# A change to a kernel

A Trainium2 kernel in raw Bass. Each change is traced through the code before it is run; then its result is given, and at the end why.

## The inputs

From the reference program:

~~~python
kernel_name = 'mk_gnn_preln_d1_gnn_r8_615f7c'
~~~

The reference program's inputs, by name, type and shape:

~~~text
x: float32 [1250, 768]
src: int32 [20000]
dst: int32 [20000]
edge_type_34: int32 [20000]
L0_gnn_W_rel: float32 [34, 768, 768]
L0_gnn_W_root: float32 [768, 768]
L0_gnn_b_rgcn: float32 [768]
L0_gnn_W_gcn: float32 [768, 768]
L0_gnn_b_gcn: float32 [768]
~~~

## The kernel

This version passes the check below. Parts that the changes do not touch are left out, as marked.

~~~python
import concourse.bass as bass
from concourse import mybir
from contextlib import ExitStack
def relational_gnn_kernel(
    nc: bass.Bass,
    x: bass.AP,
    src: bass.AP,
    dst: bass.AP,
    edge_type: bass.AP,
    W_rel: bass.AP,
    W_root: bass.AP,
    b_rgcn: bass.AP,
# ... lines 13 to 15 left out
):
    f32, f32r, f16, i32 = mybir.dt.float32, mybir.dt.float32r, mybir.dt.float16, mybir.dt.int32
    ALU = mybir.AluOpType
    ACT = mybir.ActivationFunctionType
    AX = mybir.AxisListType
    P = 128
    N, D = x.shape
    E = src.shape[0]
    R = W_rel.shape[0]
    ND, NB = 125, 10
    WIDE = 112
    PARTS = ((0, WIDE), (WIDE, ND))
    EP, ET = 125, 160
# ... lines 29 to 31 left out
    KC = D // P
    HALF = D // 2
    BANK = 512
    G = R + NB
    MSG_TILES = (E + R * P) // P
    U = 6
    AGG_TILES = -(-((E + NB * (P - 1)) // P) // U) * U
    TW = 192
    assert MSG_TILES % 2 == 0 and max(MSG_TILES, AGG_TILES) < TW
    assert MSG_TILES * P + ET < 1 << 15
    LAYERS = R + 2
# ... lines 43 to 47 left out
    SURE_PAIRS = ET // 2
    assert 2 * SURE_PAIRS <= MSG_TILES and ET % 2 == 0 and (MSG_TILES - 2 * SURE_PAIRS) % NB == 0
    AGG_GROUPS = AGG_TILES // U
# ... lines 51 to 57 stand in the diff
        return ap.rearrange("(b d) f -> d b f", b=NB)
    def weights(ap):
        return ap.rearrange("(c p) n -> p c n", c=KC)
    with ExitStack() as ctx:
        def sb(name, shape, dt):
            return ctx.enter_context(nc.sbuf_tensor(name, shape, dt))
        def sem(name):
            return ctx.enter_context(nc.semaphore(name))
        ring_at = -(-nc.sbuf_base // 32) * 32
        sb("ring_memory", [P, 5 * WN], f32)
        free_at = [ring_at + 8 * WN]
        def placed(name, shape, dt, size):
            here = free_at[0]
            free_at[0] += -(-size // 32) * 32
            assert free_at[0] <= ring_at + 16 * WN
            return nc.alloc_sbuf_tensor_at(name, shape, dt, offset=here)
# ... lines 74 to 80 stand in the diff
        alo = [sb(f"a_lo{u}", [P, KC, P], f32r) for u in range(2)]
# ... lines 82 to 88 stand in the diff
        dinv = sb("dinv", [ND, NB], f32)
        degree = sb("degree_kept", [ND, NB], f32)
        ident = sb("identity", [P, P], f32)
        iota_i = sb("iota_i", [P, R * NB], i32)
        iota_f = sb("iota_f", [P, TW], f32)
        iota_h = sb("iota_h", [P, R * NB], f16)
        part_i = sb("part_i", [P, 1], i32)
        part_f = sb("part_f", [P, 1], f32)
        invbuf = [sb(f"invbuf{u}", [P, 1], f32) for u in range(2)]
        selector = [sb(f"selector{u}", [P, P], f32) for u in range(3)]
        psT = [ctx.enter_context(nc.psum_tensor(f"psT{u}", [P, 2 * BANK], f32)) for u in range(2)]
        psY = [ctx.enter_context(nc.psum_tensor(f"psY{u}", [P, 2 * BANK], f32)) for u in range(2)]
        def tview(u, m):
            return psT[u][:, 0:D].rearrange("p (c m) -> p c m", c=KC)[:, :, 0:m]
# ... lines 103 to 106 left out
        def agg_psum(n):
            bank = (psY[0], psY[1], psT[0])[n]
            return bank[0:ND, :].rearrange("p (h n) -> p h n", h=2)[:, :, 0:HALF]
        def halves(ap):
            return ap.rearrange("p (h n) -> p h n", h=2)
# ... lines 112 to 118 stand in the diff
        s_dp1, s_dist, s_hotd = sem("dst_numbers_ready"), sem("distances_ready"), sem("dst_in_block_onehots_ready")
        s_wload, s_whi, s_wlo = sem("w_loaded"), sem("w_hi_ready"), sem("w_lo_ready")
        s_dT, s_dhi, s_dlo = sem("dense_transposed"), sem("dense_hi"), sem("dense_lo")
        s_dprod, s_dev = sem("dense_product"), sem("dense_evacuated")
        s_sm_in, s_sm = sem("small_operand"), sem("small_product")
        s_hot, s_tab = sem("onehots_ready"), sem("onehots_used")
        s_hot2, s_tab2 = sem("dst_onehots_ready"), sem("dst_onehots_used")
        s_tables2 = sem("dst_tables_ready")
# ... lines 127 to 142 stand in the diff
        s_self = sem("start_sums_ready")
        prep = ctx.enter_context(ExitStack())
        def tmp(name, shape, dt):
            return prep.enter_context(nc.sbuf_tensor(name, shape, dt))
        edges_i = placed("edges_i", [EP, 3, ET], i32, 12 * ET)
        src_f, dst_f, rel_f, blk_f, dp1_f, cell_f = (
# ... lines 149 to 153 left out
        pos_f = placed("pos_f", [EP, 2, ET], f32, 8 * ET)
        pos_i = placed("pos_i", [EP, 2, ET], i32, 8 * ET)
        DEEP = COLS // 2
        distance = rows[1][0:EP, :].bitcast(f16)[:, 0:DEEP * P].rearrange("p (k n) -> p k n", k=DEEP)
# ... lines 158 to 164 stand in the diff
        savec = tmp("first_column", [EP, G], f32)
        tri = tmp("tri", [P, P], f32)
        ones = tmp("ones", [P, P], f32)
# ... lines 168 to 172 left out
        sums = tmp("small_products", [1, 2, TW + 2 + NB], f32)
        upto = tmp("blocks_up_to", [G, NB], f32)
        tri_t = tmp("tri_tiles", [G, G], f32)
        cmpt = tmp("starts_compared", [G, 2, TW], f32)
        rel_t = tmp("rel_of_tile", [P, TW], f32)
# ... lines 178 to 184 stand in the diff
        oh_m1 = [placed(f"oh_m1{u}", [EP, MSG_TILES], f32, 4 * MSG_TILES) for u in range(DEEP)]
# ... lines 186 to 195 stand in the diff
            return isinstance(j, int) and j == 0
        def every_pair(eng, pair, between=None):
            pair(0)
# ... lines 199 to 206 left out
        def layer_of(eng, t):
            word = eng.value_load(ctrl[0:1, LAYER, bass.ds(t, 1)], min_val=0, max_val=4 * R - 1)
            return word // 4, (word // 2) % 2, word % 2
        def tiles_done(eng):
            return eng.value_load(ctrl[0:1, TOTAL, 0:1], min_val=2 * SURE_PAIRS, max_val=MSG_TILES)
        def later_groups(eng, group):
            with eng.Fori(1, SURE_GROUPS) as j:
                group(j)
            total = dst_tiles_done(eng)
            with eng.Fori(SURE_GROUPS, AGG_GROUPS) as j:
                with eng.If(U * j < total):
                    group(j)
        def dst_tiles_done(eng):
            return eng.value_load(ctrl[0:1, TOTAL, 1:2], min_val=U * SURE_GROUPS, max_val=AGG_TILES)
        def tiles_to_end(eng, b):
            if b == NB - 1:
                return dst_tiles_done(eng)
            return eng.value_load(ctrl[0:1, END, b:b + 1], min_val=1, max_val=AGG_TILES)
        @block.sync
        def _(sp):
            for n, a in enumerate((src, dst, edge_type)):
                sp.dma_start(edges_i[:, n, :], a.rearrange("(p t) -> p t", p=EP)).then_inc(s_edges, 16)
            for lo, hi in PARTS:
                sp.dma_start(xt[lo:hi, :, :], nodes(x)[lo:hi, :, :]).then_inc(s_x, 16)
# ... lines 231 to 237 stand in the diff
                sp.dma_start(wraw[:, :, :],
                             W_rel[bass.ds(r, 1), :, :].rearrange("o (c p) n -> p (o c) n", c=KC)
                             ).then_inc(s_wload, 16)
# ... lines 241 to 259 stand in the diff
                    sp.dma_start(xw_dram[b * ND + lo:b * ND + hi, :], acc[lo:hi, b, :]).then_inc(s_xwst, 16)
            for b in range(NB):
                sp.wait_ge(s_fin, b + 1)
                for lo, hi in PARTS:
                    sp.dma_start(out[b * ND + lo:b * ND + hi, :], acc[lo:hi, b, :]).then_inc(s_out, 16)
            sp.wait_ge(s_out, 32 * NB)
        @block.gpsimd
        def _(pool):
            nc.gpsimd.iota(iota_i[:, :], [[1, R * NB]], base=0, channel_multiplier=0).then_inc(s_iota, 1)
            nc.gpsimd.iota(part_i[:, :], [[0, 1]], base=0, channel_multiplier=1).then_inc(s_iota, 1)
            nc.gpsimd.memset(selector[0][:, :], 0.0).then_inc(s_zero, 1)
            for n in range(2):
                cs = slice(n * KC // 2, (n + 1) * KC // 2)
# ... lines 273 to 282 stand in the diff
            pool.wait_ge(s_hst, 32 * NB)
            def gather_h(t, u):
                nc.gpsimd.indirect_dma_start(
                    rows[u][:, :], None, h_dram,
                    bass.IndirectOffsetOnAxis(idx_src[:, t:t + 1], 0)).then_inc(s_rows[u], 16)
            def gather_inverse(t, u):
# ... lines 289 to 339 stand in the diff
                for n in range(2):
                    cs = slice(n * KC // 2, (n + 1) * KC // 2)
                    nc.scalar.copy(dest(cs), wraw[:, cs, :]).then_inc(s_whi, 1)
            def distances(g):
                if not (isinstance(g, int) and g == 0):
                    act.wait_ge(s_hotd, g)
                for k in range(DEEP):
                    last = nc.scalar.activation(distance[:, k, :], iota_h[0:EP, 1:P + 1], ACT.Abs,
                                                bias=dp1_f[:, bass.ds(g * DEEP + k, 1)], scale=-1.0)
                last.then_inc(s_dist, 1)
            def in_block_onehots(g, half):
                act.wait_ge(s_dist, g + 1)
                nc.scalar.activation(oh_d[:, half, :, :], distance[:, :, :], ACT.Relu,
                                     bias=ones[0:EP, 0:1], scale=-1.0).then_inc(s_hotd, 1)
# ... lines 354 to 406 left out
            act.wait_ge(s_tab, ET)
            split_hi(lambda cs: wr[:, 1, 0, cs, :])
            act.wait_ge(s_ctrl, 1)
            def tile_hi(t, u):
                act.wait_ge(s_T, t + 1)
                nc.scalar.copy(ahi[u][:, :, :], tview(0, P)).then_inc(s_hi, 1)
            def split_next_hi(t, very_first):
                rel, slot, first = layer_of(act, t)
                with act.If(first == 1):
                    if not very_first:
# ... lines 417 to 438 stand in the diff
                act.dma_start(inv_dram.rearrange("(b d r) o -> d b (r o)", b=NB, r=R)[lo:hi, :, :],
                              inv[lo:hi, :, :]).then_inc(s_invst, 16)
# ... lines 441 to 447 stand in the diff
                nc.scalar.activation(halves(acc[:, b, :]), yview(b % 2, ND), ACT.Copy,
                                     scale=dinv[:, b:b + 1]).then_inc(s_xw, 1)
            for b in range(NB):
                act.wait_ge(s_dT, NB + b + 1)
                if b >= 2:
                    act.wait_ge(s_dprod, NB + b - 1)
                nc.scalar.copy(ahi[b % 2][:, :, 0:ND], tview(1, ND)).then_inc(s_dhi, 1)
                if b:
                    gcn_out(b - 1)
# ... lines 457 to 465 stand in the diff
            V = nc.vector
            def step(ins):
                chain[0] += 1
                ins.then_inc(s_dve, 1)
                dve.wait_ge(s_dve, chain[0])
# ... lines 471 to 475 left out
                step(V.tensor_tensor(y, root, t, ALU.mult))
            dve.wait_ge(s_iota, 2)
            V.tensor_copy(part_f[:, :], part_i[:, :])
# ... lines 479 to 486 stand in the diff
            V.tensor_scalar(mcol[:, 5:6], part_f[:, :], float(R), None, ALU.is_ge)
            step(V.tensor_scalar(ident[:, :], iota_f[:, 0:P], part_f[:, 0:1], None, ALU.is_equal))
            V.tensor_scalar(masks[:, 0, :], ones[0:G, :], mcol[0:G, 0:1], mcol[0:G, 1:2], ALU.mult, ALU.mult)
# ... lines 490 to 492 left out
            def split_lo(dest, layer2):
                for n in range(2):
                    cs = slice(n * KC // 2, (n + 1) * KC // 2)
                    dve.wait_ge(s_whi, layer2 + (n + 1))
                    if not isinstance(layer2, int):
                        dve.sem_inc(s_passed)
                    V.tensor_tensor(dest(1, cs), wraw[:, cs, :], dest(0, cs).bitcast(f32),
                                    ALU.subtract).then_inc(s_wlo, 1)
# ... lines 501 to 505 left out
            def node_block():
                step(V.tensor_scalar(pos_i[:, 0, :], dst_f[:, :], float(RECIPROCAL), None, ALU.mult))
                step(V.tensor_scalar(pos_i[:, 0, :], pos_i[:, 0, :], 20, None, ALU.arith_shift_right))
                step(V.tensor_copy(blk_f[:, :], pos_i[:, 0, :]))
                step(V.scalar_tensor_tensor(dp1_f[:, :], blk_f[:, :], -float(ND), dst_f[:, :],
# ... lines 511 to 517 stand in the diff
                dve.wait_ge(s_dhi, b + 1)
                u = b if isinstance(b, int) and b < EARLY else 0
                V.tensor_tensor(alo[u][:, :, 0:ND], tview(0, ND), ahi[u][:, :, 0:ND].bitcast(f32),
                                ALU.subtract).then_inc(s_dlo, 1)
# ... lines 522 to 527 left out
            def totals():
                part, width = hot, ET
                part3 = scan[:, :].rearrange("p (g t) -> p g t", g=G)
                while width % 2 == 0 and width > ET // 8:
# ... lines 532 to 534 left out
                    part = part3
# ... lines 536 to 592 left out
            step(V.tensor_scalar(pos_i[:, :, :], pos_f[:, :, :], -1.0, None, ALU.add))
            step(V.tensor_scalar(lo_i, pos_i[:, :, :], P - 1, None, ALU.bitwise_and))
# ... lines 595 to 608 stand in the diff
            V.tensor_scalar(cmpt[:, 1, :], iota_f[0:G, :], ncol[:, 3:4], None,
                            ALU.is_equal).then_inc(s_sm_in, 1)
            def onehots(c, u):
                def col(a):
# ... lines 613 to 616 left out
                V.tensor_scalar(oh_c[u][:, :], iota_h[0:EP, :], col(cell_f[:, :]), None,
                                ALU.is_equal).then_inc(s_hot, 1)
# ... lines 619 to 624 left out
            V.tensor_copy(sums[0:1, 1, :], psY[1][0:1, BANK:BANK + TW + 2 + NB]).then_inc(s_sums, 1)
            def dst_onehots(c, u):
# ... lines 627 to 633 stand in the diff
            def root_block(b, peeled):
                for i in range(COLS):
# ... lines 636 to 658 left out
            step(V.tensor_scalar(tots[0:1, 0:AGG_GROUPS], tots[0:1, 0:AGG_GROUPS], sums[0:1, 1, TW + 1:TW + 2],
                                 None, ALU.is_lt))
# ... lines 661 to 676 stand in the diff
                V.tensor_tensor(alo[u][:, :, :], tview(0, P), ahi[u][:, :, :].bitcast(f32),
                                ALU.subtract).then_inc(s_lo, 1)
# ... lines 679 to 682 left out
                             .rearrange("p o c n -> p (o c) n"), 2 * rel + 4)
            columns = [True]
# ... lines 685 to 747 stand in the diff
                                ALU.subtract).then_inc(s_dlo, 1)
                if b >= 2:
                    sums_start(b - 2)
# ... lines 751 to 757 stand in the diff
            def transpose_block(source, u):
                for c in range(KC):
                    last = nc.tensor.transpose(tview(u, ND)[:, c, :], source[:, c * P:(c + 1) * P],
                                               ident[0:ND, 0:ND])
                last.then_inc(s_dT, 1)
            def product(a, m, w_hi, w_lo, bank, hs=(0, 1)):
                for h in hs:
                    o = bank[0:m, h * BANK:h * BANK + HALF]
                    for c in range(KC):
                        hi, lo = ahi[a][:, c, 0:m], alo[a][:, c, 0:m]
                        mm(o, hi, w_hi(c, h), start=(c == 0), stop=False)
                        mm(o, hi, w_lo(c, h), start=False, stop=False)
                        last = mm(o, lo, w_hi(c, h), start=False, stop=(c == KC - 1))
                return last
# ... lines 772 to 808 left out
            def root_block(b, peeled):
# ... lines 810 to 812 left out
                for i in range(COLS):
# ... lines 814 to 820 left out
                    if i == 12:
                        product(0, ND, static_w(0, 0), static_w(0, 1), psY[0], (1,)).then_inc(s_dprod, 1)
            pe.wait_ge(s_dev, EARLY)
            root_block(EARLY, True)
            with pe.Fori(EARLY + 1, NB) as b:
# ... lines 826 to 850 stand in the diff
                    if columns[0]:
# ... lines 852 to 892 stand in the diff
def kernel(**inputs):
    import numpy as _np
# ... lines 895 to 903 left out
    for i, (shape, dtype) in enumerate(_OUTS):
# ... lines 905 to 910 left out
~~~

## The check

Each version is built for the chip and then run in the instruction-level simulator with its race detector on. The run must end, and the outputs must be finite and agree with the reference within bounds. A version can fail by a data race, a semaphore race, a deadlock, NaN or inf, wrong values, a read of memory that it has not written, or a refusal by the build. The simulator fills memory that was never written with NaN and refuses most reads of bytes that still belong to an earlier tile.

## Change 1, to the kernel above

~~~diff
--- before.py
+++ after.py
@@ -51,7 +51,7 @@
     SURE_GROUPS = -(-E // (U * P))
     LAYER, BLK, TOTAL, END = range(4)
     h_dram = nc.dram_tensor("h_rows", (N, D), f32, kind="Internal").ap()
-    msg_dram = nc.dram_tensor("message_rows", (MSG_TILES * P, D), f32, kind="Internal").ap()
+    sum_dram = nc.dram_tensor("node_sums", (N + P, D), f32, kind="Internal").ap()
     inv_dram = nc.dram_tensor("inverse_counts", (N * R, 1), f32, kind="Internal").ap()
     xw_dram = nc.dram_tensor("xw_rows", (N, D), f32, kind="Internal").ap()
     def nodes(ap):
@@ -74,7 +74,12 @@
         wr = nc.alloc_sbuf_tensor_at("w_ring", [P, 2, 2, KC, D], f32r, offset=ring_at)
         wraw = nc.alloc_sbuf_tensor_at("w_raw", [P, KC, D], f32, offset=ring_at + 16 * WN)
         rows6 = wraw
-        xt = sb("x_nodes", [ND, NB, D], f32)
+        xt_at = -(-nc.sbuf_base // 32) * 32
+        sb("x_memory", [P, NB * D], f32)
+        xt = nc.alloc_sbuf_tensor_at("x_nodes", [ND, NB, D], f32, offset=xt_at)
+        rhi, rlo = ([nc.alloc_sbuf_tensor_at(f"rows_{name}{u}", [P, D], f32r, offset=xt_at + 4 * D * (2 * u + n))
+                     for u in range(2)] for n, name in enumerate(("hi", "lo")))
+        xe = nc.alloc_sbuf_tensor_at("x_at_end", [ND, NB, D], f32, offset=ring_at)
         acc = sb("acc", [ND, NB, D], f32)
         rows = [sb(f"h_gathered{u}", [P, D], f32) for u in range(2)]
         ahi = [sb(f"a_hi{u}", [P, KC, P], f32r) for u in range(2)]
@@ -82,7 +87,23 @@
         ysb = [sb(f"y_out{u}", [P, D], f32) for u in range(2)]
         idx_src = sb("idx_src", [P, TW], i32)
         idx_cell = sb("idx_cell", [P, TW], i32)
-        idx_msg = sb("idx_msg", [P, TW], i32)
+        late_at = [xt_at + 16 * D]
+        def after_x(name, shape, dt, size):
+            here = late_at[0]
+            late_at[0] += -(-size // 32) * 32
+            assert late_at[0] <= xt_at + 4 * NB * D
+            return nc.alloc_sbuf_tensor_at(name, shape, dt, offset=here)
+        dst1, into, apart, again, repeated = (
+            after_x(name, [P, TW], f32, 4 * TW) for name in ("row_dst_plus_1", "row_dst", "spare_row_less_dst",
+                                                              "row_is_spare", "repeated"))
+        sum_row = [sb(f"sum_row{u}", [P, 1], i32) for u in range(2)]
+        same = [after_x(f"same_dst{u}", [P, P], f32r, 4 * P) for u in range(2)]
+        earlier = sb("earlier_rows", [P, P], f32)
+        diag = [sb(f"dst_diagonal{u}", [P, P], f16) for u in range(2)]
+        ident_h = sb("identity_h", [P, P], f16)
+        ones_h = sb("ones_h", [P, P], f16)
+        repeats = after_x("repeats", [P, P], f32, 4 * P)
+        spare_row = sb("spare_row", [P, 1], f32)
         idx_xw = sb("idx_xw", [P, TW], i32)
         dloc = sb("dst_local", [P, TW], f32)
         ctrl = sb("ctrl", [1, 4, TW], i32)
@@ -112,7 +133,7 @@
         s_edges, s_x, s_bias = sem("edges_loaded"), sem("x_loaded"), sem("bias_loaded")
         s_iota = sem("iota_made")
         s_dve = sem("vector_step")
-        s_zero, s_fill = sem("zero_rows_made"), sem("zero_rows_stored")
+        s_zero, s_spare = sem("zero_rows_made"), sem("spare_rows_stored")
         s_stats, s_std, s_norm = sem("stats_ready"), sem("std_ready"), sem("norm_ready")
         s_h, s_hst = sem("h_ready"), sem("h_stored")
         s_pos, s_sums, s_ctrl = sem("places_ready"), sem("small_products_copied"), sem("control_table_ready")
@@ -127,16 +148,18 @@
         s_inv, s_invst = sem("inverse_ready"), sem("inverse_stored")
         s_deg, s_sdeg = sem("degree_ready"), sem("sqrt_degree_ready")
         s_tables = sem("tables_ready")
-        s_xb, s_rb = sem("x_plus_bias"), sem("root_plus_bias")
+        s_rb = sem("root_plus_bias")
         s_rows = [sem(f"rows_gathered{u}") for u in range(2)]
         s_invg = [sem(f"inverse_gathered{u}") for u in range(2)]
         s_T, s_hi, s_lo = sem("tile_transposed"), sem("tile_hi"), sem("tile_lo")
         s_prod, s_evac = sem("tile_product"), sem("tile_evacuated")
-        s_yst = [sem(f"messages_stored{u}") for u in range(2)]
-        s_g6 = [[sem(f"agg{ph}_gathered{u}") for u in range(U)] for ph in range(2)]
-        s_sel = [sem(f"agg{ph}_selector") for ph in range(2)]
-        s_ap = [sem(f"agg{ph}_product") for ph in range(2)]
-        s_aa = [sem(f"agg{ph}_added") for ph in range(2)]
+        s_rhi, s_rlo = sem("rows_hi"), sem("rows_lo")
+        s_diag, s_bc, s_same = sem("dst_diagonal"), sem("dst_broadcast"), sem("same_dst_ready")
+        s_dup, s_again, s_sidx = sem("repeated_rows_counted"), sem("repeated_rows_known"), sem("sum_row_ready")
+        s_sc, s_rootst, s_accl = sem("messages_added"), sem("root_stored"), sem("sums_loaded")
+        s_xe, s_bg, s_xeb = sem("x_loaded_again"), sem("gcn_bias_loaded"), sem("x_plus_gcn_bias")
+        s_g6 = [sem(f"agg_gathered{u}") for u in range(U)]
+        s_sel, s_ap, s_aa = sem("agg_selector"), sem("agg_product"), sem("agg_added")
         s_passed = sem("waits_passed")
         s_xw, s_xwst = sem("xw_ready"), sem("xw_stored")
         s_fin, s_out = sem("out_ready"), sem("out_stored")
@@ -158,7 +181,7 @@
         lo_i = pos_f[:, :, :].bitcast(i32)
         lo_f = tmp("lo_f", [EP, 2, ET], f32)
         hi_f = tmp("hi_f", [EP, 2, ET], f32)
-        edge_v = tmp("edge_values", [EP, 3, ET], f32)
+        edge_v = tmp("edge_values", [EP, 2, ET], f32)
         tot = tmp("totals", [EP, G], f32)
         tots = tmp("totals_scan", [EP, G], f32)
         delta = tmp("delta", [EP, G], f32)
@@ -178,7 +201,7 @@
         stats = tmp("bn_stats", [ND, 2, 6], f32)
         mv = tmp("mean_var", [ND, NB, 2], f32)
         nrm = tmp("norm", [ND, 3, NB], f32)
-        brow, bgcn = ysb[0][0:ND, :], ysb[1][0:ND, :]
+        brow, bgcn = ysb[0][0:ND, :], rows[0][0:ND, :]
         free_at[0] = scan_at
         oh_d = placed("dst_onehots", [EP, 2, DEEP, P], f16, 4 * DEEP * P)
         oh_lo1 = [placed(f"oh_lo1{u}", [EP, P], f32, 4 * P) for u in range(DEEP)]
@@ -186,10 +209,10 @@
         oh_c = [placed(f"oh_c{u}", [EP, NB * R], f16, 2 * NB * R) for u in range(DEEP)]
         assert free_at[0] <= pos_at
         oh_lo2 = [tmp(f"oh_lo2{u}", [EP, P], f16) for u in range(2)]
-        oh_m2 = [tmp(f"oh_m2{u}", [EP, 3, AGG_TILES], f16) for u in range(2)]
-        word = tmp("table_words", [P, 5, TW], i32)
-        cnt = tmp("cell_counts", [ND, NB, R], f32)
-        inv = tmp("inverse", [ND, NB, R], f32)
+        oh_m2 = [tmp(f"oh_m2{u}", [EP, 2, AGG_TILES], f16) for u in range(2)]
+        word = after_x("table_words", [P, 3, TW], i32, 12 * TW)
+        cnt = after_x("cell_counts", [ND, NB, R], f32, 4 * NB * R)
+        inv = after_x("inverse", [ND, NB, R], f32, 4 * NB * R)
         deg = tmp("degree", [ND, 3, NB], f32)
         block = ctx.enter_context(nc.Block())
         def first_pair(j):
@@ -231,7 +254,6 @@
             sp.dma_start(wraw[:, :, :], weights(W_root)).then_inc(s_wload, 16)
             for lo, hi in PARTS:
                 sp.dma_start(brow[lo:hi, :], b_rgcn.partition_broadcast(hi - lo)).then_inc(s_bias, 16)
-                sp.dma_start(bgcn[lo:hi, :], b_gcn.partition_broadcast(hi - lo)).then_inc(s_bias, 16)
             def load_relation(r):
                 sp.wait_ge(s_wlo, 2 * r + 2)
                 sp.wait_ge(s_whi, 2 * r + 2)
@@ -241,19 +263,27 @@
             sp.wait_ge(s_hst, 32 * EARLY)
             load_relation(0)
             sp.wait_ge(s_zero, 1)
-            part = (MSG_TILES - 2 * SURE_PAIRS) // NB * P
-            spare = part * D // (P * P)
-            for b in range(NB):
-                sp.wait_ge(s_hst, 32 * (b + 1))
-                at = 2 * SURE_PAIRS * P + b * part
-                sp.dma_start(msg_dram[at:at + part, :].rearrange("r (k d) -> (r k) d", d=P)
-                             .rearrange("(n p) d -> p n d", p=P),
-                             selector[0][:, :].unsqueeze(1).broadcast_to((P, spare, P))).then_inc(s_fill, 16)
+            sp.dma_start(sum_dram[N:N + P, :].rearrange("p (k d) -> p k d", d=P),
+                         selector[0][:, :].unsqueeze(1).broadcast_to((P, KC, P))).then_inc(s_spare, 16)
+            for b in range(NB):
+                sp.wait_ge(s_rb, b + 1)
+                for lo, hi in PARTS:
+                    sp.dma_start(sum_dram[b * ND + lo:b * ND + hi, :], acc[lo:hi, b, :]).then_inc(s_rootst, 16)
             with sp.Fori(1, R) as r:
                 load_relation(r)
             sp.wait_ge(s_wlo, 2 * R + 2)
             sp.wait_ge(s_whi, 2 * R + 2)
             sp.dma_start(wraw[:, :, :], weights(W_gcn)).then_inc(s_wload, 16)
+            sp.wait_ge(s_sc, tiles_done(sp) * 16)
+            sp.sem_inc(s_passed)
+            for b in range(NB):
+                for lo, hi in PARTS:
+                    sp.dma_start(acc[lo:hi, b, :], sum_dram[b * ND + lo:b * ND + hi, :]).then_inc(s_accl, 16)
+            for lo, hi in PARTS:
+                sp.dma_start(bgcn[lo:hi, :], b_gcn.partition_broadcast(hi - lo)).then_inc(s_bg, 16)
+            sp.wait_ge(s_dT, NB + 1)
+            for lo, hi in PARTS:
+                sp.dma_start(xe[lo:hi, :, :], nodes(x)[lo:hi, :, :]).then_inc(s_xe, 16)
             for b in range(NB):
                 sp.wait_ge(s_xw, b + 1)
                 for lo, hi in PARTS:
@@ -273,10 +303,8 @@
                 pool.wait_ge(s_whi, n + 1)
                 nc.gpsimd.tensor_tensor(wr[:, 0, 1, cs, :], wraw[:, cs, :], wr[:, 0, 0, cs, :].bitcast(f32),
                                         ALU.subtract).then_inc(s_wlo, 1)
-            pool.wait_ge(s_bias, 64)
-            for b in range(NB):
-                pool.wait_ge(s_h, b + 1)
-                nc.gpsimd.tensor_tensor(xt[:, b, :], xt[:, b, :], bgcn, ALU.add).then_inc(s_xb, 1)
+            pool.wait_ge(s_bias, 32)
+            for b in range(NB):
                 pool.wait_ge(s_dev, b + 1)
                 nc.gpsimd.tensor_tensor(acc[:, b, :], acc[:, b, :], brow, ALU.add).then_inc(s_rb, 1)
             pool.wait_ge(s_tables, 1)
@@ -289,51 +317,66 @@
                 nc.gpsimd.indirect_dma_start(
                     invbuf[u][:, :], None, inv_dram,
                     bass.IndirectOffsetOnAxis(idx_cell[:, t:t + 1], 0)).then_inc(s_invg[u], 16)
+            def add_messages(u):
+                nc.gpsimd.indirect_dma_start(
+                    sum_dram, bass.IndirectOffsetOnAxis(sum_row[u][:, 0:1], 0), ysb[u][:, :], None,
+                    compute_op=ALU.add).then_inc(s_sc, 16)
             def pair(j):
                 for u in range(2):
-                    pool.wait_ge(s_T, 2 * j + (u + 1))
-                    gather_h(2 * j + (u + 2), u)
-                    if not first_pair(j):
-                        pool.wait_ge(s_evac, 2 * j + (u - 1))
-                    gather_inverse(2 * j + u, u)
+                    t = 2 * j + u
+                    pool.wait_ge(s_rlo, t + 1)
+                    gather_h(t + 2, u)
+                    if t >= 2:
+                        pool.wait_ge(s_evac, t - 1)
+                    gather_inverse(t, u)
+                    if t >= 1:
+                        pool.wait_ge(s_evac, t)
+                        pool.wait_ge(s_sidx, t)
+                        if t >= 2:
+                            pool.wait_ge(s_sc, 16 * (t - 1))
+                        add_messages(1 - u)
             for u in range(2):
                 gather_h(u, u)
             pool.wait_ge(s_invst, 32)
-            pool.wait_ge(s_fill, 16 * NB)
+            pool.wait_ge(s_spare, 16)
+            pool.wait_ge(s_rootst, 32 * NB)
             for j in range(SURE_PAIRS):
                 pair(j)
             total = tiles_done(pool)
             for j in range(SURE_PAIRS, MSG_TILES // 2):
                 with pool.If(2 * j < total):
                     pair(j)
-            for ph, index, table in ((0, idx_msg, msg_dram), (1, idx_xw, xw_dram)):
-                def gather_rows(w, u):
-                    nc.gpsimd.indirect_dma_start(
-                        rows6[:, u, :], None, table,
-                        bass.IndirectOffsetOnAxis(index[:, w:w + 1], 0)).then_inc(s_g6[ph][u], 16)
-                def group(j):
-                    for u in range(U):
-                        pool.wait_ge(s_ap[ph], U * j + (u - U + 1))
-                        gather_rows(U * j + u, u)
-                if ph == 0:
-                    pool.wait_ge(s_tables2, 1)
-                    for u in range(2):
-                        pool.wait_ge(s_yst[u], tiles_done(pool) * 8)
-                        pool.sem_inc(s_passed)
-                    pool.wait_ge(s_whi, 2 * LAYERS)
-                    pool.wait_ge(s_wlo, 2 * LAYERS)
-                else:
-                    pool.wait_ge(s_ap[0], dst_tiles_done(pool))
-                    pool.sem_inc(s_passed)
-                    pool.wait_ge(s_xwst, 32 * NB)
+            pool.wait_ge(s_evac, tiles_done(pool))
+            pool.sem_inc(s_passed)
+            pool.wait_ge(s_sidx, tiles_done(pool))
+            pool.sem_inc(s_passed)
+            pool.wait_ge(s_sc, tiles_done(pool) * 16 - 16)
+            pool.sem_inc(s_passed)
+            add_messages(1)
+            pool.wait_ge(s_bg, 32)
+            pool.wait_ge(s_xe, 32)
+            for b in range(NB):
+                nc.gpsimd.tensor_tensor(xe[:, b, :], xe[:, b, :], bgcn, ALU.add).then_inc(s_xeb, 1)
+            def gather_rows(w, u):
+                nc.gpsimd.indirect_dma_start(
+                    rows6[:, u, :], None, xw_dram,
+                    bass.IndirectOffsetOnAxis(idx_xw[:, w:w + 1], 0)).then_inc(s_g6[u], 16)
+            def group(j):
                 for u in range(U):
-                    gather_rows(u, u)
-                for j in range(1, SURE_GROUPS):
+                    pool.wait_ge(s_ap, U * j + (u - U + 1))
+                    gather_rows(U * j + u, u)
+            pool.wait_ge(s_tables2, 1)
+            pool.wait_ge(s_whi, 2 * LAYERS)
+            pool.wait_ge(s_wlo, 2 * LAYERS)
+            pool.wait_ge(s_xwst, 32 * NB)
+            for u in range(U):
+                gather_rows(u, u)
+            for j in range(1, SURE_GROUPS):
+                group(j)
+            dst_total = dst_tiles_done(pool)
+            for j in range(SURE_GROUPS, AGG_GROUPS):
+                with pool.If(U * j < dst_total):
                     group(j)
-                dst_total = dst_tiles_done(pool)
-                for j in range(SURE_GROUPS, AGG_GROUPS):
-                    with pool.If(U * j < dst_total):
-                        group(j)
         @block.scalar
         def _(act):
             def split_hi(dest):
@@ -417,22 +460,26 @@
                         act.wait_ge(s_prod, t)
                     act.wait_ge(s_wload, rel * 16 + 48)
                     split_hi(lambda cs: wr[:, bass.ds(1 - slot, 1), 0, cs, :].rearrange("p o c n -> p (o c) n"))
+            def rows_hi(u, count):
+                act.wait_ge(s_rows[u], 16 * count)
+                nc.scalar.copy(rhi[u][:, :], rows[u][:, :]).then_inc(s_rhi, 1)
             def tile_out(t, u, j):
                 act.wait_ge(s_prod, t + 1)
                 act.wait_ge(s_invg[u], 16 * j + 16)
                 if not first_pair(j):
-                    act.wait_ge(s_yst[u], 16 * j)
+                    act.wait_ge(s_sc, 16 * (t - 1))
                 nc.scalar.activation(halves(ysb[u][:, :]), yview(u, P), ACT.Copy,
                                      scale=invbuf[u][:, 0:1]).then_inc(s_evac, 1)
-                act.wait_ge(s_evac, t + 1)
-                act.dma_start(msg_dram[bass.ds(t * P, P), :], ysb[u][:, :]).then_inc(s_yst[u], 16)
             def pair(j):
                 for u in range(2):
                     if not (first_pair(j) and u == 0):
                         act.wait_ge(s_prod, 2 * j + u)
                     tile_hi(2 * j + (u + 1), 1 - u)
+                    rows_hi(u, j + 2)
                     split_next_hi(2 * j + u, first_pair(j) and u == 0)
                     tile_out(2 * j + u, u, j)
+            rows_hi(0, 1)
+            rows_hi(1, 1)
             tile_hi(0, 0)
             act.wait_ge(s_inv, 1)
             for lo, hi in PARTS:
@@ -441,7 +488,6 @@
             act.wait_ge(s_deg, 1)
             nc.scalar.activation(deg[:, 1, :], deg[:, 0, :], ACT.Sqrt).then_inc(s_sdeg, 1)
             act.wait_ge(s_rb, NB)
-            act.wait_ge(s_xb, NB)
             every_pair(act, pair)
             def gcn_out(b):
                 act.wait_ge(s_dprod, NB + b + 1)
@@ -457,9 +503,9 @@
             gcn_out(NB - 1)
             act.wait_ge(s_xwst, 32 * NB)
             for b in range(NB):
-                act.wait_ge(s_aa[1], tiles_to_end(act, b))
+                act.wait_ge(s_aa, tiles_to_end(act, b))
                 act.sem_inc(s_passed)
-                nc.scalar.mul(acc[:, b, :], xt[:, b, :], dinv[:, b:b + 1]).then_inc(s_fin, 1)
+                nc.scalar.mul(acc[:, b, :], xe[:, b, :], dinv[:, b:b + 1]).then_inc(s_fin, 1)
         @block.vector
         def _(dve):
             chain = [0]
@@ -479,8 +525,12 @@
             V.tensor_copy(iota_h[:, :], iota_i[:, :])
             V.memset(ones[:, :], 1.0)
             V.memset(c128[:, :], float(P))
+            V.memset(ones_h[:, :], 1.0)
             step(V.tensor_copy(iota_f[:, :], iota_i[:, 0:TW]))
             V.tensor_scalar(tri[:, :], iota_f[:, 0:P], part_f[:, 0:1], None, ALU.is_gt)
+            V.tensor_scalar(earlier[:, :], iota_f[:, 0:P], part_f[:, 0:1], None, ALU.is_lt)
+            V.tensor_scalar(ident_h[:, :], iota_f[:, 0:P], part_f[:, 0:1], None, ALU.is_equal)
+            V.tensor_scalar(spare_row[:, :], part_f[:, :], float(N), None, ALU.add)
             V.tensor_scalar(mcol[:, 0:1], part_f[:, :], 1.0, None, ALU.is_ge)
             V.tensor_scalar(mcol[:, 1:2], part_f[:, :], float(R), None, ALU.is_lt)
             V.tensor_scalar(mcol[:, 2:3], part_f[:, :], float(R + 1), None, ALU.is_ge)
@@ -511,7 +561,8 @@
                                             ALU.mult, ALU.add))
                 V.scalar_tensor_tensor(cell_f[:, :], blk_f[:, :], float(R), rel_f[:, :], ALU.mult, ALU.add)
                 step(V.tensor_scalar(dp1_f[:, :], dp1_f[:, :], 1.0, None, ALU.add))
-                step(V.tensor_copy(edge_v[:, 2, :], src_f[:, :]))
+                V.tensor_scalar(dst_f[:, :], dst_f[:, :], 1.0, None, ALU.add)
+                step(V.tensor_copy(edge_v[:, 1, :], src_f[:, :]))
                 V.scalar_tensor_tensor(src_f[:, :], src_f[:, :], 2048.0, dst_f[:, :],
                                        ALU.mult, ALU.add).then_inc(s_dp1, 1)
             def dense_lo(b):
@@ -595,14 +646,7 @@
             step(V.tensor_scalar(pos_i[:, :, :], pos_i[:, :, :], 7, None, ALU.arith_shift_right))
             V.tensor_copy(lo_f[:, :, :], lo_i).then_inc(s_pos, 1)
             step(V.tensor_copy(hi_f[:, :, :], pos_i[:, :, :]))
-            step(V.tensor_scalar(pos_i[:, 1, :], lo_i[:, 0, :], 15, None, ALU.bitwise_and))
-            step(V.tensor_copy(pos_f[:, 1, :], pos_i[:, 1, :]))
-            step(V.scalar_tensor_tensor(edge_v[:, 1, :], pos_f[:, 1, :], float(P), dp1_f[:, :],
-                                        ALU.mult, ALU.add))
-            step(V.tensor_tensor(pos_f[:, 0, :], lo_f[:, 0, :], pos_f[:, 1, :], ALU.subtract))
-            step(V.tensor_scalar(pos_f[:, 0, :], pos_f[:, 0, :], 1.0 / 16, None, ALU.mult))
-            step(V.scalar_tensor_tensor(edge_v[:, 0, :], hi_f[:, 0, :], 8.0, pos_f[:, 0, :],
-                                        ALU.mult, ALU.add))
+            step(V.tensor_copy(edge_v[:, 0, :], dp1_f[:, :]))
             dve.wait_ge(s_sm, 3)
             step(V.tensor_copy(ncol[:, 3:4], psY[1][0:G, BANK:BANK + 1]))
             V.tensor_scalar(cmpt[:, 0, :], iota_f[0:G, :], ncol[:, 3:4], None, ALU.is_ge)
@@ -627,7 +671,7 @@
                 def col(a):
                     return a[:, bass.ds(c, 1)]
                 V.tensor_scalar(oh_lo2[u][:, :], iota_h[0:EP, 0:P], col(lo_f[:, 1, :]), None, ALU.is_equal)
-                for n in range(3):
+                for n in range(2):
                     last = V.tensor_scalar(oh_m2[u][:, n, :], iota_h[0:EP, 0:AGG_TILES], col(hi_f[:, 1, :]),
                                            col(edge_v[:, n, :]), ALU.is_equal, ALU.mult)
                 last.then_inc(s_hot2, 1)
@@ -661,16 +705,52 @@
             step(V.tensor_reduce(savec[0:1, 1:2], tots[0:1, 0:AGG_GROUPS], AX.X, ALU.add))
             V.tensor_scalar(ctrl[0:1, TOTAL, 1:2], savec[0:1, 1:2], float(U), float(U * SURE_GROUPS),
                             ALU.mult, ALU.max).then_inc(s_ctrl, 1)
-            for a in (idx_src, idx_cell, idx_msg, idx_xw):
+            for a in (idx_src, idx_cell, idx_xw):
                 V.memset(a[:, :], 0)
+            V.memset(dst1[:, :], 0.0)
             step(V.memset(dloc[:, :], -1.0))
             dve.wait_ge(s_tab, ET)
             M = MSG_TILES
             step(V.tensor_copy(word[:, 0, 0:M], psT[1][:, 0:M]))
             V.tensor_scalar(idx_src[:, 0:M], word[:, 0, 0:M], 11, None, ALU.arith_shift_right).then_inc(s_tables, 1)
             step(V.tensor_scalar(word[:, 1, 0:M], word[:, 0, 0:M], 2047, None, ALU.bitwise_and))
-            V.scalar_tensor_tensor(idx_cell[:, 0:M], word[:, 1, 0:M], float(R), rel_t[:, 0:M],
-                                   ALU.mult, ALU.add)
+            step(V.tensor_copy(dst1[:, 0:M], word[:, 1, 0:M]))
+            def diagonal(t, u):
+                V.tensor_scalar(diag[u][:, :], ident_h[:, :], dst1[:, bass.ds(t, 1)], None,
+                                ALU.mult).then_inc(s_diag, 1)
+            diagonal(0, 0)
+            diagonal(1, 1)
+            V.tensor_scalar(again[:, :], dst1[:, :], 0.0, None, ALU.is_equal)
+            step(V.tensor_scalar(into[:, :], dst1[:, :], -1.0, None, ALU.add))
+            V.tensor_scalar(apart[:, :], into[:, :], spare_row[:, 0:1], -1.0, ALU.subtract, ALU.mult)
+            step(V.tensor_scalar(word[:, 2, :], into[:, :], 0.0, None, ALU.max))
+            step(V.scalar_tensor_tensor(idx_cell[:, 0:M], word[:, 2, 0:M], float(R), rel_t[:, 0:M],
+                                        ALU.mult, ALU.add))
+            def same_dst(t, u, bank):
+                dve.wait_ge(s_bc, t + 1)
+                col = dst1[:, bass.ds(t, 1)]
+                V.tensor_scalar(same[u][:, :], bank, col, None, ALU.is_equal).then_inc(s_same, 1)
+                dve.wait_ge(s_same, t + 1)
+                V.tensor_tensor(repeats[:, :], same[u][:, :].bitcast(f32), earlier[:, :],
+                                ALU.mult).then_inc(s_dup, 1)
+                dve.wait_ge(s_dup, 2 * t + 1)
+                V.tensor_reduce(repeated[:, bass.ds(t, 1)], repeats[:, :], AX.X, ALU.add).then_inc(s_dup, 1)
+            def sum_rows(t, u):
+                dve.wait_ge(s_dup, 2 * t + 2)
+                V.tensor_scalar(again[:, bass.ds(t, 1)], repeated[:, bass.ds(t, 1)], again[:, bass.ds(t, 1)], 1.0,
+                                ALU.max, ALU.min).then_inc(s_again, 1)
+                if not isinstance(t, int):
+                    dve.wait_ge(s_sc, 16 * (t - 1))
+                    dve.sem_inc(s_passed)
+                dve.wait_ge(s_again, t + 1)
+                V.tensor_scalar(sum_row[u][:, :], apart[:, bass.ds(t, 1)], again[:, bass.ds(t, 1)],
+                                into[:, bass.ds(t, 1)], ALU.mult, ALU.add).then_inc(s_sidx, 1)
+            def rows_lo(t, u):
+                dve.wait_ge(s_rhi, t + 1)
+                V.tensor_tensor(rlo[u][:, :], rows[u][:, :], rhi[u][:, :].bitcast(f32),
+                                ALU.subtract).then_inc(s_rlo, 1)
+            for u in range(2):
+                same_dst(u, u, psY[1][:, u * BANK:u * BANK + P])
             split_lo(lambda part, cs: wr[:, 1, part, cs, :], 2)
             def tile_lo(t, u):
                 dve.wait_ge(s_hi, t + 1)
@@ -685,63 +765,39 @@
             def pair(j):
                 for u in range(2):
                     tile_lo(2 * j + (u + 1), 1 - u)
+                    diagonal(2 * j + (u + 2), u)
+                    rows_lo(2 * j + (u + 2), u)
                     if columns[0]:
                         if not first_pair(j):
                             dve.wait_ge(s_tab2, 2 * j + (u - 1))
                         dst_onehots(2 * j + u, u)
+                    same_dst(2 * j + (u + 2), u, psT[1][:, BANK:BANK + P])
+                    sum_rows(2 * j + u, u)
                     split_next_lo(2 * j + u)
             def unpack():
                 columns[0] = False
                 A = AGG_TILES
                 dve.wait_ge(s_tab2, ET)
-                V.tensor_copy(idx_xw[:, 0:A], psT[1][:, 2 * A:3 * A])
-                V.tensor_copy(word[:, 0, 0:A], psT[1][:, 0:A])
-                step(V.tensor_copy(word[:, 1, 0:A], psT[1][:, A:2 * A]))
-                step(V.tensor_scalar(word[:, 2, 0:A], word[:, 1, 0:A], 7, None, ALU.arith_shift_right))
-                V.scalar_tensor_tensor(idx_msg[:, 0:A], word[:, 0, 0:A], 16.0, word[:, 2, 0:A],
-                                       ALU.mult, ALU.add)
-                step(V.tensor_scalar(word[:, 3, 0:A], word[:, 1, 0:A], P - 1, None, ALU.bitwise_and))
-                V.tensor_scalar(dloc[:, 0:A], word[:, 3, 0:A], -1.0, None, ALU.add).then_inc(s_tables2, 1)
+                V.tensor_copy(idx_xw[:, 0:A], psT[1][:, A:2 * A])
+                V.tensor_scalar(dloc[:, 0:A], psT[1][:, 0:A], -1.0, None, ALU.add).then_inc(s_tables2, 1)
                 dve.wait_ge(s_sdeg, 1)
                 V.tensor_copy(degree[:, :], deg[:, 0, :])
                 inverse_sqrt(dinv[:, :], deg[:, 0, :], deg[:, 1, :], deg[:, 2, :])
+            rows_lo(0, 0)
             tile_lo(0, 0)
+            rows_lo(1, 1)
             step(V.tensor_copy(cnt[:, :, :], psT[1][0:ND, BANK:BANK + NB * R].rearrange("p (b r) -> p b r", b=NB)))
             V.tensor_reduce(deg[:, 0, :], cnt[:, :, :], AX.X, ALU.add)
             step(V.tensor_scalar(inv[:, :, :], cnt[:, :, :], 1.0, None, ALU.max))
             V.tensor_scalar(deg[:, 0, :], deg[:, 0, :], 1.0, None, ALU.add).then_inc(s_deg, 1)
             V.reciprocal(inv[:, :, :], inv[:, :, :]).then_inc(s_inv, 1)
             every_pair(dve, pair, unpack)
-            def aggregate(ph, into):
-                def select(w, u):
-                    V.tensor_scalar(selector[u][:, :], iota_f[:, 0:P], dloc[:, bass.ds(w, 1)], None,
-                                    ALU.is_equal).then_inc(s_sel[ph], 1)
-                def add(w, u):
-                    blk = dve.value_load(ctrl[0:1, BLK, bass.ds(w, 1)], min_val=0, max_val=NB - 1)
-                    dve.wait_ge(s_ap[ph], w + 1)
-                    if not (isinstance(w, int) and w == 0):
-                        dve.wait_ge(s_aa[ph], w)
-                    sums = into[:, bass.ds(blk, 1), :].rearrange("p o (h n) -> p (o h) n", h=2)
-                    V.tensor_tensor(sums, agg_psum(u), sums, ALU.add).then_inc(s_aa[ph], 1)
-                select(0, 0)
-                select(1, 1)
-                for w in range(U):
-                    select(w + 2, (w + 2) % 3)
-                    add(w, w % 3)
-                def group(j):
-                    for u in range(U):
-                        select(U * j + (u + 2), (u + 2) % 3)
-                        add(U * j + u, u % 3)
-                later_groups(dve, group)
-            dve.wait_ge(s_rb, NB)
-            dve.wait_ge(s_fill, 16 * NB)
-            aggregate(0, acc)
             step(V.tensor_tensor(deg[:, 1, :], degree[:, :], dinv[:, :], ALU.mult))
             def sums_start(b):
                 dve.wait_ge(s_xw, b + 1)
-                V.scalar_tensor_tensor(xt[:, b, :], xt[:, b, :], deg[:, 1, b:b + 1], acc[:, b, :],
+                dve.wait_ge(s_xeb, b + 1)
+                V.scalar_tensor_tensor(xe[:, b, :], xe[:, b, :], deg[:, 1, b:b + 1], acc[:, b, :],
                                        ALU.mult, ALU.add).then_inc(s_self, 1)
-            dve.wait_ge(s_xb, NB)
             for b in range(NB):
                 dve.wait_ge(s_dhi, NB + b + 1)
                 V.tensor_tensor(alo[b % 2][:, :, 0:ND], tview(1, ND), ahi[b % 2][:, :, 0:ND].bitcast(f32),
@@ -751,7 +807,26 @@
             sums_start(NB - 2)
             sums_start(NB - 1)
             dve.wait_ge(s_self, NB)
-            aggregate(1, xt)
+            def select(w, u):
+                V.tensor_scalar(selector[u][:, :], iota_f[:, 0:P], dloc[:, bass.ds(w, 1)], None,
+                                ALU.is_equal).then_inc(s_sel, 1)
+            def add(w, u):
+                blk = dve.value_load(ctrl[0:1, BLK, bass.ds(w, 1)], min_val=0, max_val=NB - 1)
+                dve.wait_ge(s_ap, w + 1)
+                if not (isinstance(w, int) and w == 0):
+                    dve.wait_ge(s_aa, w)
+                sums = xe[:, bass.ds(blk, 1), :].rearrange("p o (h n) -> p (o h) n", h=2)
+                V.tensor_tensor(sums, agg_psum(u), sums, ALU.add).then_inc(s_aa, 1)
+            select(0, 0)
+            select(1, 1)
+            for w in range(U):
+                select(w + 2, (w + 2) % 3)
+                add(w, w % 3)
+            def group(j):
+                for u in range(U):
+                    select(U * j + (u + 2), (u + 2) % 3)
+                    add(U * j + u, u % 3)
+            later_groups(dve, group)
         @block.tensor
         def _(pe):
             mm = nc.tensor.matmul
@@ -826,25 +901,35 @@
                 root_block(b, False)
             def dst_move(c, u, start, stop):
                 pe.wait_ge(s_hot2, c + 1)
-                mm(psT[1][:, 0:3 * AGG_TILES], oh_lo2[u][:, :],
+                mm(psT[1][:, 0:2 * AGG_TILES], oh_lo2[u][:, :],
                    oh_m2[u][:, :, :].rearrange("p v t -> p (v t)"), start=start, stop=stop,
                    skip_group_check=True).then_inc(s_tab2, 1)
-            def tile_transpose(t, u, count):
-                pe.wait_ge(s_rows[u], 16 * count)
+            def broadcast_dst(t, u, bank):
+                pe.wait_ge(s_diag, t + 1)
+                mm(bank, ones_h[:, :], diag[u][:, :], start=True, stop=True).then_inc(s_bc, 1)
+            def tile_merge(t, u):
+                pe.wait_ge(s_same, t + 1)
+                pe.wait_ge(s_rlo, t + 1)
                 for c in range(KC):
-                    last = nc.tensor.transpose(tview(0, P)[:, c, :], rows[u][:, c * P:(c + 1) * P], ident[:, :])
+                    cs = slice(c * P, (c + 1) * P)
+                    mm(tview(0, P)[:, c, :], rhi[u][:, cs], same[u][:, :], start=True, stop=False)
+                    last = mm(tview(0, P)[:, c, :], rlo[u][:, cs], same[u][:, :], start=False, stop=True)
                 last.then_inc(s_T, 1)
             def tile_product(t, u):
                 rel, slot, _ = layer_of(pe, t)
                 pe.wait_ge(s_wlo, 2 * rel + 4)
                 part = [wr[:, bass.ds(slot, 1), k, :, :].rearrange("p o c n -> p (o c) n") for k in range(2)]
-                product(u, P, lambda c, h: part[0][:, c, h * HALF:(h + 1) * HALF],
-                        lambda c, h: part[1][:, c, h * HALF:(h + 1) * HALF], psY[u]).then_inc(s_prod, 1)
+                def half(h):
+                    return product(u, P, lambda c, h: part[0][:, c, h * HALF:(h + 1) * HALF],
+                                   lambda c, h: part[1][:, c, h * HALF:(h + 1) * HALF], psY[u], (h,))
+                half(0)
+                broadcast_dst(t + 2, u, psT[1][:, BANK:BANK + P])
+                half(1).then_inc(s_prod, 1)
             columns = [True]
             def pair(j):
                 for u in range(2):
                     pe.wait_ge(s_lo, 2 * j + (u + 1))
-                    tile_transpose(2 * j + (u + 1), 1 - u, j + (1 + u))
+                    tile_merge(2 * j + (u + 1), 1 - u)
                     if not first_pair(j):
                         pe.wait_ge(s_evac, 2 * j + (u - 1))
                     tile_product(2 * j + u, u)
@@ -852,41 +937,39 @@
                         dst_move(2 * j + u, u, first_pair(j) and u == 0, False)
             def columns_done():
                 columns[0] = False
-            pe.wait_ge(s_tables, 1)
-            tile_transpose(0, 0, 1)
+            for u in range(2):
+                broadcast_dst(u, u, psY[1][:, u * BANK:u * BANK + P])
+            tile_merge(0, 0)
             every_pair(pe, pair, columns_done)
             pe.wait_ge(s_evac, tiles_done(pe))
-            def aggregate(ph):
-                def sums(w, u, count):
-                    pe.wait_ge(s_sel[ph], w + 1)
-                    pe.wait_ge(s_g6[ph][u], 16 * count)
-                    for h in range(2):
-                        last = mm(agg_psum(u % 3)[:, h, :], selector[u % 3][:, 0:ND],
-                                  rows6[:, u, :][:, h * HALF:(h + 1) * HALF], start=True, stop=True)
-                    last.then_inc(s_ap[ph], 1)
-                for u in range(U):
-                    if u >= 3:
-                        pe.wait_ge(s_aa[ph], u - 2)
-                    sums(u, u, 1)
-                def group(j):
-                    for u in range(U):
-                        pe.wait_ge(s_aa[ph], U * j + (u - 2))
-                        sums(U * j + u, u, j + 1)
-                later_groups(pe, group)
-            aggregate(0)
             slot = (R + 1) % 2
-            pe.wait_ge(s_aa[0], tiles_to_end(pe, 0))
+            pe.wait_ge(s_accl, 32)
             transpose_block(acc[:, 0, :], 1)
-            pe.wait_ge(s_aa[0], dst_tiles_done(pe))
             for b in range(NB):
                 pe.wait_ge(s_dlo, NB + b + 1)
                 if b < NB - 1:
+                    pe.wait_ge(s_accl, 32 * b + 64)
                     transpose_block(acc[:, b + 1, :], 1)
                 if b >= 2:
                     pe.wait_ge(s_xw, b - 1)
                 product(b % 2, ND, static_w(slot, 0), static_w(slot, 1), psY[b % 2]).then_inc(s_dprod, 1)
             pe.wait_ge(s_xw, NB)
-            aggregate(1)
+            def sums(w, u, count):
+                pe.wait_ge(s_sel, w + 1)
+                pe.wait_ge(s_g6[u], 16 * count)
+                for h in range(2):
+                    last = mm(agg_psum(u % 3)[:, h, :], selector[u % 3][:, 0:ND],
+                              rows6[:, u, :][:, h * HALF:(h + 1) * HALF], start=True, stop=True)
+                last.then_inc(s_ap, 1)
+            for u in range(U):
+                if u >= 3:
+                    pe.wait_ge(s_aa, u - 2)
+                sums(u, u, 1)
+            def group(j):
+                for u in range(U):
+                    pe.wait_ge(s_aa, U * j + (u - 2))
+                    sums(U * j + u, u, j + 1)
+            later_groups(pe, group)
 _INS = ['x', 'src', 'dst', 'edge_type_34', 'L0_gnn_W_rel', 'L0_gnn_W_root', 'L0_gnn_b_rgcn', 'L0_gnn_W_gcn',
         'L0_gnn_b_gcn']
 _OUTS = [((1250, 768), 'float32')]
~~~

### Trace

1. Inventory of the diff, in order.
   - DRAM: `msg_dram` gives way to `sum_dram`, (N+P, D).
   - SBUF: `xt` moves onto `x_memory`. `rhi`, `rlo` and the `after_x` tensors overlay it. `xe` overlays the weight ring at `ring_at`. `bgcn` moves to `rows[0]`.
   - Semaphores: `s_fill`, `s_xb`, `s_yst` and the phase-0 aggregation set go. `s_sc`, `s_rootst`, `s_accl`, `s_bc`, `s_same`, `s_sidx` and others arrive.
   - SP stores root sums, then reloads `acc` and x. Pool scatter-adds messages.
   - ACT splits gathered rows. DVE builds equality matrices and row numbers.
   - PE replaces the tile transpose by `tile_merge`, adds `broadcast_dst`, and drops one aggregation.

2. Space. With 125·160 = 20000 edges, the assertion on `(MSG_TILES - 2 * SURE_PAIRS) % NB` admits R=34 and MSG_TILES=190, which also fits `edge_type_34`. D=768 gives `x_memory` 30720 bytes, of which `rhi`/`rlo` take the first 12288.
   - `after_x`: 5·768 + 2·512 + 512 + 2304 + 2·1376 = 10432 bytes, under 18432.
   - Outside it, the removed `idx_msg`, `word`, `cnt`, `inv` and third planes outweigh the small new tensors.

3. Is a repeated destination inside one scatter lost? The Trainium skill warns that duplicate indices in one accumulating DMA keep one addend.
   - `earlier` is j<p, so `repeated[p]` counts earlier equal rows.
   - A repeat gets again=1 and goes to `apart + into` = N+p, unique per partition. Padding has dst1=0, hence again=1 as well.
   - `tile_merge` multiplies rows by the equality matrix, so the first row carries the whole sum. Equal destinations in a tile share the relation, so one inverse scales the sum. The numbers hold.

4. Exactness. dst+1 ≤ 1250 and src ≤ 1249 are exact in f16. src·2048 + dst + 1 stays under 2^24, and the mask 2047 recovers dst+1. In `dst_f += 1`, the following `step` on the in-order DVE finishes before `src_f` reads it. `dloc` subtracts 1 from dp1, giving -1 for empty slots.

5. Two accumulating DMAs in flight? `add_messages` for t-1 waits `s_sc` ≥ 16(t-1), which means adds 0..t-2 have landed. At t=1 nothing precedes. At t=100 it is 1584. The last add waits total·16-16. `s_rootst` 320 and `s_spare` 16 precede the first add, so `sum_dram` is initialized.

6. Buffer reuse by the scatter. `sum_row[u]` and `ysb[u]` for t were read by add t-2; DVE and ACT wait 16(t-1), covering it. `brow` in `ysb[0]` is done at `s_rb` = NB, which ACT awaits.

7. Rows pipeline. Pool gathers t+2 into `rows[u]` after `s_rlo` t+1, so both ACT and DVE have read tile t. ACT rewrites `rhi[u]` after `tile_hi(t+1)` saw `s_T` t+2, hence merge t has finished. `rows_lo` follows `s_rhi`. `same[u]` is rewritten later still on DVE.

8. PSUM. `broadcast_dst(2)` writes psT[1] bank 1, where `cnt` was read. It waits `s_diag` 3, and `diagonal(2,0)` comes after the `cnt` step. A later broadcast waits for a diagonal issued after the previous `same_dst` read. `dst_move` accumulates in bank 0 (2·168=336 columns), untouched by bank 1's start flag. Merge groups in psT[0] close before the next opens.

9. Does the loop jam? At Pool step t, `s_evac` t needs ACT's `rows_hi` of tile t+1 (gathered at step t-1), the inverse from step t-1 and adds through t-3. `s_sidx` t needs broadcast t+1, issued after `half(0)` of product t-1, which needs `diagonal(t+1)`, earlier in the same DVE step. No cycle appears. The furthest column, total+1 ≤ 191, is inside TW=192.

10. Tail overlays. `bgcn` overwrites `rows[0]` after all adds. The last read of `rows[0]`, `rows_lo(total,0)`, feeds merge total, then `tile_hi`, then the last `s_evac`, which Pool awaits before its last add. `xe` spans 30720 of slot 0's 36864 bytes. W_gcn is in slot (R+1)%2 = 1, and `s_dT` NB+1 follows all tile products.

11. SP's `tiles_done` load follows `s_wlo` 2R+2, which DVE raises after `s_ctrl`. `selector[0]` zeros are read by the `s_spare` DMA; DVE's first `select` comes after `s_xeb`, which Pool raises later. Static `xt` readers: Pool's bias add is gone, and DVE and ACT reach the overlays only after root blocks. Some of those lines are left out.

12. `acc` reload: twenty DMAs share `s_accl`, while PE waits `s_accl` 32 and then `32 * b + 64`. Could later increments fill an early wait? On silicon yes: the Trainium skill says completion is not FIFO per issuing engine and advises one semaphore per in-flight slot. In the passing version SP waits `s_hst, 32 * (b + 1)` step by step on a similar shared count, though without consuming the data. Whether the simulator counts same-queue DMAs as ordered is not printed, so this place stays open.

13. Gcn tail. `sums_start` waits `s_xw` and `s_xeb`. Pool's `xe` adds wait `s_bg` and `s_xe`, both full totals. SP reaches the xw stores after `s_dT` NB+1, which needs only `s_accl`. No cycle.

14. Weighing. Arithmetic, slots, banks and liveness close. The riskiest access is PE's transpose of `acc[:, 0, :]` behind `pe.wait_ge(s_accl, 32)`, with all loads on one SP queue in issue order. The wait names the right count, but closes only if that queue's completions are taken in order. If it fails, it would be there, as a semaphore or data race. A pass is forecast, with moderate confidence.

Verdict before the run: it passes the check (chance of passing: 60 in 100).

### Result

The version failed with a semaphore race.

~~~text
SemaphoreRace: PE (I-8321) waits for semaphore $158 sums_loaded >= 32, which can be met by SP (I-191) (incremented it to 16), SP (I-192) (incremented it to 32) and also by SP (I-197) (incremented it to 112), SP (I-198) (incremented it to 128): on hardware the wait may pass after either.
~~~

## Trying a fix

Step 12 found this fault. PE's `pe.wait_ge(s_accl, 32)` needs I-191 and I-192, block 0's parts; I-197 and I-198, block 3's, reach 112 and 128 on the same `sums_loaded`. Each block needs its own semaphore, including for `32 * b + 64`, which keeps the loads pipelined.

~~~diff
--- before.py
+++ after.py
@@ -157,5 +157,6 @@
         s_diag, s_bc, s_same = sem("dst_diagonal"), sem("dst_broadcast"), sem("same_dst_ready")
         s_dup, s_again, s_sidx = sem("repeated_rows_counted"), sem("repeated_rows_known"), sem("sum_row_ready")
-        s_sc, s_rootst, s_accl = sem("messages_added"), sem("root_stored"), sem("sums_loaded")
+        s_sc, s_rootst = sem("messages_added"), sem("root_stored")
+        s_accl = [sem(f"sums_loaded{b}") for b in range(NB)]
         s_xe, s_bg, s_xeb = sem("x_loaded_again"), sem("gcn_bias_loaded"), sem("x_plus_gcn_bias")
         s_g6 = [sem(f"agg_gathered{u}") for u in range(U)]
@@ -279,5 +280,5 @@
             for b in range(NB):
                 for lo, hi in PARTS:
-                    sp.dma_start(acc[lo:hi, b, :], sum_dram[b * ND + lo:b * ND + hi, :]).then_inc(s_accl, 16)
+                    sp.dma_start(acc[lo:hi, b, :], sum_dram[b * ND + lo:b * ND + hi, :]).then_inc(s_accl[b], 16)
             for lo, hi in PARTS:
                 sp.dma_start(bgcn[lo:hi, :], b_gcn.partition_broadcast(hi - lo)).then_inc(s_bg, 16)
@@ -944,10 +945,10 @@
             pe.wait_ge(s_evac, tiles_done(pe))
             slot = (R + 1) % 2
-            pe.wait_ge(s_accl, 32)
+            pe.wait_ge(s_accl[0], 32)
             transpose_block(acc[:, 0, :], 1)
             for b in range(NB):
                 pe.wait_ge(s_dlo, NB + b + 1)
                 if b < NB - 1:
-                    pe.wait_ge(s_accl, 32 * b + 64)
+                    pe.wait_ge(s_accl[b + 1], 32)
                     transpose_block(acc[:, b + 1, :], 1)
                 if b >= 2:
~~~

Each block's semaphore receives exactly two increments of 16, so a wait for 32 counts all of them and no other load can meet it. The same loads still precede the same transposes, so no new cycle arises. Nine more semaphores are needed; with this one numbered 158 and few declared after it, 256 should hold them. A later fault in the tail or in left-out lines could still show, so a pass is likely but not certain. Chance of passing: 77 in 100.

The patched version ran through, but was refused by a rule of the check.

~~~text
negative_wait: it waits on a semaphore against a negative constant, or a register that may be negative, for which a chip waits for ever: leave such a wait out: ['Pool_tmp_3071']
~~~

### A second try, on top of the first

The first cause was right: the race on `sums_loaded` no longer shows, and a refusal hidden behind it does. The message names one Pool register, `Pool_tmp_3071`. In Pool's printed code the only wait that subtracts from a loaded register is `pool.wait_ge(s_sc, tiles_done(pool) * 16 - 16)`. Its loaded bounds give a positive count, but the rule evidently does not credit them. Pool's other subtractions, such as `t - 1`, use Python integers. The change added that wait so that the add of tile total-2 lands before the last add. A repair must keep this order without the subtraction. At t = 2j+1 `pair` issues add 2j, so waiting there for 16·t counts adds 0 to 2j. When the pair loop ends, all but the last add have landed.

~~~diff
--- before.py
+++ after.py
@@ -337,4 +337,6 @@
                             pool.wait_ge(s_sc, 16 * (t - 1))
                         add_messages(1 - u)
+                    if u == 1:
+                        pool.wait_ge(s_sc, 16 * t)
             for u in range(2):
                 gather_h(u, u)
@@ -351,6 +353,4 @@
             pool.sem_inc(s_passed)
             pool.wait_ge(s_sidx, tiles_done(pool))
-            pool.sem_inc(s_passed)
-            pool.wait_ge(s_sc, tiles_done(pool) * 16 - 16)
             pool.sem_inc(s_passed)
             add_messages(1)
~~~

The new counts are constants, 16 at t = 1 and 48 at t = 3, each the full total of the adds issued so far, so no uncounted increment can meet them early. The wait needs only a DMA that is already issued, so it adds no cycle. The removed `sem_inc` has no printed waiter. ACT and DVE also subtract in their `s_sc` waits, but the message lists Pool alone. The previous version ran through, so a pass is likely. Chance of passing: 87 in 100.

The patched version passed the check.

The run confirms both patches together; the patched version was not run on a chip. The block semaphores cure the race and keep the reload pipelined. The new `s_sc` wait orders more than needed: only the last pair needs it, yet it stands in each, so Pool gives up the overlap of add 2j with the next pair's first gathers. That Pool's waits for `tiles_done(pool)` on `s_evac` and `s_sidx` cover the tile of the last add rests on an even loaded total. The lines that write it are left out; the passing kernel's wait for `tiles_done(pool) * 8` on each `s_yst[u]` rests on the same.

## Why change 1 failed

The deciding rule is in the Trainium skill: DMA completion is not FIFO per issuing engine, and it asks for one semaphore per in-flight slot. Before the change nothing reloaded `acc`: PE's transposes waited on `s_aa[0]`, which DVE raised one add after another.

A chip could be harmed too (not run). On SP's queue a 13-partition part uses at most 13 engines, so at least 3 counts are posted without waiting for its data. The later blocks' parts add their counts to the same semaphore, so PE could transpose stale `acc` rows.

The second refusal follows the check's own rule: a wait may not take a register that may be negative. Here, by the `min_val` in `tiles_done`, the loaded total is at least 2·80 = 160, so the count was at least 2544 and this program would not have waited for ever on that ground. The second patch therefore meets the check's rule and mends no fault that a chip would have met.

The trace in hindsight. Step 12 reached the right lines, asked the right question and cited the skill's statement that completion is not FIFO, then left the place "open". It leaned on `s_hst, 32 * (b + 1)`, which it admitted did not consume the data. Step 14 let the wait close "if that queue's completions are taken in order", the very order the cited rule denies, and forecast a pass. Counting would have settled it: twenty DMAs with no wait between them, 320 counts, and a wait for 32.

Step 5 stands on order: one add at a time is in flight on `s_sc`. It read "total·16-16" only as a count and did not ask how the check would judge a subtraction from a loaded register. The patched version keeps that order with constants. Step 13's complete totals for `s_bg` (32) and `s_xe` (32) are a safe form that `s_accl` lacked.

To carry over. When a change issues several DMAs that raise one semaphore, with no wait between them, check every wait below the full total of the increments in flight: unless the later DMAs are held back until it passes, or until the DMAs that it counts have landed, it does not say which ones landed.
